# A change to a kernel

A Trainium2 kernel in Tile for eight cores. Each change is traced through the code before it is run; then its result is given, and at the end why.

## The inputs

From the reference program:

~~~python
kernel_name = 'mk_adj_ffn_d2_adj_256_c34b57'
~~~

The reference program's inputs, by name, type and shape, before any split over the cores:

~~~text
x: bfloat16 [3327, 256]
adj: bfloat16 [3327, 3327]
L0_gnn_W: bfloat16 [256, 256]
L0_ffn_Wg: bfloat16 [8, 256]
L0_ffn_bg: bfloat16 [8]
L0_ffn_W1: bfloat16 [8, 1024, 256]
L0_ffn_b1: bfloat16 [8, 1024]
L0_ffn_W2: bfloat16 [8, 256, 1024]
L0_ffn_b2: bfloat16 [8, 256]
L1_gnn_W: bfloat16 [256, 256]
L1_gnn_b: bfloat16 [256]
L1_ffn_ln_w: bfloat16 [256]
L1_ffn_ln_b: bfloat16 [256]
L1_ffn_W: bfloat16 [256, 256]
L1_ffn_b: bfloat16 [256]
~~~

## The kernel

This version passes the check below.

~~~python
import concourse.bass as bass
import concourse.tile as tile
from concourse import mybir
from concourse.masks import make_identity
ACT = mybir.ActivationFunctionType
ALU = mybir.AluOpType
AX = mybir.AxisListType
BF = mybir.dt.bfloat16
HF = mybir.dt.float16
ENG = mybir.EngineType
F32 = mybir.dt.float32
I32 = mybir.dt.int32
N = 3327
NP = 3328
CAP = 160
NS = 8 * CAP
NB = NS // 128
PAD = 3224
L = 416
T = 832
Q = 104
KT = 26
EPS = 1e-5
DSPLIT = 1664
RG = [list(range(8))]
MAGIC = 1594964096.0
K1 = -2.253598286535116
K0 = 2.2827170399537615
FFN_STEP = 3.6
FFN_GROUPS = ((0,), (1,), (2,), (3,))
FFN_ORDER = (
    (-1.171, "vT", 0), (-0.712, "tanh", 0), (-0.594, "I", 0), (0.001, "silu", 0), (0.15, "mean", 0), (0.916, "m2", 0),
    (0.998, "vT", 2), (1.125, "sq", 0), (1.131, "tanh", 2), (1.161, "u", 0), (1.198, "E2", 0), (1.393, "vT", 1),
    (1.422, "x", 0), (1.449, "ev", 0), (1.604, "seed", 0), (1.667, "z", 0), (1.691, "tanh", 1), (1.788, "I", 2),
    (1.887, "I", 1), (1.907, "silu", 2), (2.085, "dg", 0), (2.357, "mean", 2), (2.63, "silu", 1), (2.64, "m2", 2),
    (2.736, "u", 2), (2.788, "sq", 2), (2.801, "E2", 2), (2.801, "m2", 1), (2.834, "mean", 1), (2.921, "ev", 2),
    (2.976, "vT", 3), (2.982, "sq", 1), (2.984, "E2", 1), (3.042, "u", 1), (3.573, "tanh", 3), (3.601, "x", 2),
    (3.696, "I", 3), (3.739, "seed", 2), (3.756, "ev", 1), (3.785, "x", 1), (3.954, "z", 2), (4.061, "seed", 1),
    (4.235, "dg", 2), (4.28, "z", 1), (4.34, "silu", 3), (4.661, "dg", 1), (4.791, "m2", 3), (5.038, "mean", 3),
    (5.199, "sq", 3), (5.442, "E2", 3), (5.458, "u", 3), (5.548, "x", 3), (5.677, "ev", 3), (5.768, "seed", 3),
    (6.09, "z", 3), (6.274, "dg", 3),
)
def input_shard_spec():
    c = ("core_a", "core_b", "hbm")
    return {"L0_ffn_W1": (c, None, None), "L0_ffn_W2": (c, None, None)}
def kernel(tc, ins, outs):
    nc = tc.nc
    V, S_, G_, PE = nc.vector, nc.scalar, nc.gpsimd, nc.tensor
    out = outs[0]
    pid = nc.partition_id()
    off = pid * Q
    off3 = nc.s_assert_within(off + 3 * T - (pid + 1) // 8, 0, N - Q, skip_runtime_bounds_check_because="pid < 8")
    def mm(o, l, r, start, stop):
        PE.matmul(o, l, r, start=start, stop=stop, skip_group_check=True)
    def allgather(dst, src, pattern, **sizes):
        with tc.collective(replica_groups=RG, shared_outs=[dst], sems=1) as cc:
            inc = cc.remote_dma_broadcast_einops(
                dst, src, remote_sem=cc.sems[0], repeat=pattern, sizes=sizes or None)
            cc.wait_inc(cc.sems[0], inc, acquire=[dst])
    with tc.sbuf_pool(name="const", bufs=1) as C:
        S_.preload_act_table_set("silu_and_others")
        xl = C.tile([Q, 4, 256], BF, name="xl")
        x = ins["x"]
        AP_ = tc.sbuf_pool(name="apool", bufs=1)
        A_pool = AP_.__enter__()
        A = A_pool.tile([Q, 4, NP], BF, name="A")
        adj = ins["adj"]
        S_.dma_start(out=xl[:, 0:3, :], in_=x[0:3 * T, :].rearrange("(t c) d -> t c d", c=T)[:, bass.ds(off, Q), :]
                     .rearrange("t q d -> q t d"))
        S_.dma_start(out=xl[:, 3, :], in_=x[bass.ds(off3, Q), :])
        for t in range(4):
            o = off + t * T if t < 3 else off3
            nc.sync.dma_start(out=A[:, t, 0:PAD], in_=adj[bass.ds(o, Q), 0:PAD])
            nc.sync.dma_start(out=A[:, t, PAD + 1:NP], in_=adj[bass.ds(o, Q), PAD:N])
            G_.memset(A[:, t, PAD:PAD + 1], 0.0)
        WP_ = tc.sbuf_pool(name="wraw", bufs=1)
        WP = WP_.__enter__()
        ld = nc.sync.dma_start
        wsm = {}
        wsm["L0_gnn_W"] = WP.tile([128, 2, 256], BF, name="L0_gnn_Ws")
        ld(out=wsm["L0_gnn_W"][:], in_=ins["L0_gnn_W"].rearrange("(b p) d -> p b d", p=128))
        w1s = WP.tile([128, 8, 256], BF, name="w1s")
        w2s = WP.tile([128, 2, 1024], BF, name="w2s")
        ld(out=w1s[:], in_=ins["L0_ffn_W1"][0].rearrange("(b p) d -> p b d", p=128))
        ld(out=w2s[:], in_=ins["L0_ffn_W2"][0].rearrange("(b p) d -> p b d", p=128))
        wg = WP.tile([8, 256], BF, name="wg")
        ld(out=wg[:], in_=ins["L0_ffn_Wg"][:, :])
        bg = C.tile([1, 8], BF, name="bg")
        ld(out=bg[:], in_=ins["L0_ffn_bg"][None, :])
        b1s = WP.tile([64, 128], BF, name="b1s")
        ld(out=b1s[:], in_=ins["L0_ffn_b1"].rearrange("e (b p) -> (e b) p", p=128))
        b2 = C.tile([8, 256], BF, name="b2")
        ld(out=b2[:], in_=ins["L0_ffn_b2"][:, :])
        for nm in ("L1_gnn_W", "L1_ffn_W"):
            wsm[nm] = WP.tile([128, 2, 256], BF, name=nm + "s")
            ld(out=wsm[nm][:], in_=ins[nm].rearrange("(b p) d -> p b d", p=128))
        vec = WP.tile([128, 2, 2], BF, name="vec")
        ld(out=vec[:, 0, :], in_=ins["L1_gnn_b"].rearrange("(h p) -> p h", p=128))
        ld(out=vec[:, 1, :], in_=ins["L1_ffn_ln_b"].rearrange("(h p) -> p h", p=128))
        fb = C.tile([1, 256], BF, name="fb")
        ld(out=fb[:], in_=ins["L1_ffn_b"][None, :])
        lnw = WP.tile([128, 256], BF, name="lnw")
        ld(out=lnw[:], in_=ins["L1_ffn_ln_w"][None, :].broadcast_to([128, 256]))
        ib = C.tile([128, 128], BF, name="ib")
        make_identity(nc, ib[:])
        ih = C.tile([128, 128], HF, name="ih")
        V.tensor_copy(ih[:], ib[:])
        i01 = C.tile([128, 128], HF, name="i01")
        V.tensor_scalar(i01[:], ib[:], 0.01, None, ALU.mult)
        if32 = C.tile([128, 128], F32, name="if32")
        V.tensor_copy(if32[:], ib[:])
        oneb = C.tile([1, 128], BF, name="oneb")
        V.memset(oneb[:], 1.0)
        kc = C.tile([128, 2, 9], F32, name="kc")
        V.memset(kc[:], 0.0)
        V.memset(kc[:, :, 0], 1.0)
        V.memset(kc[:, :, 3], K1)
        V.memset(kc[:, :, 6], K0)
        class Rsqrt:
            def __init__(self, name, rows=Q, W=2, early=False):
                self.rows, self.W = rows, W
                self.sd = C.tile([rows, W, 9], F32, name="sd" + name)
                self.so = C.tile([rows, W, 9], F32, name="so" + name)
                (V if early else G_).memset(self.sd[:], 0.0)
                self.x = self.sd[:, :, 3:9].rearrange("q w (a b) -> q w a b", b=3)[:, :, :, 0]
                self.r = self.so[:, :, 7]
            def wide(self, ap):
                return ap[:, :, None].broadcast_to([self.rows, self.W, 2])
            def run(self):
                self.seed()
                self.scan()
            def seed(self):
                yo = self.sd[:].rearrange("q w (a b) -> q w a b", b=3)[:, :, :, 1:3]
                xi = self.sd[:, :, 3:4, None].broadcast_to([self.rows, self.W, 3, 2])
                V.tensor_scalar(yo.bitcast(I32), xi.bitcast(I32), -0.5, MAGIC, ALU.mult, ALU.add)
            def scan(self):
                f = "q w k -> q (w k)"
                V.tensor_tensor_scan(self.so[:].rearrange(f), self.sd[:].rearrange(f),
                                     kc[:self.rows, 0:self.W, :].rearrange(f), 0.0, ALU.mult, ALU.add)
            def at(self, i):
                return self.so[:, i, 7:8]
        WA = C.tile([128, 8, 4096], BF, name="WA")
        wown = C.tile([128, 4096], BF, name="wown")
        w0T = C.tile([128, 2, 256], BF, name="w0T")
        w1gT = C.tile([128, 2, 256], BF, name="w1gT")
        wfT = WP.tile([128, 2, 256], BF, name="wfT")
        wpT = C.tile([128, 2, 256], HF, name="wpT")
        wgT = C.tile([128, 2, 8], BF, name="wgT")
        b1 = C.tile([128, 64], F32, name="b1")
        cB = C.tile([128, 256], F32, name="cB")
        bcol = C.tile([128, 2], F32, name="bcol")
        AT = C.tile([128, KT, L], BF, name="AT")
        G = [C.tile([128, 13, 258], HF, name=f"G{H}") for H in range(2)]
        Sl = C.tile([Q, 4, 258], HF, name="Sl")
        mv = C.tile([Q, 4, 2], F32, name="mv")
        st = C.tile([Q, 4, 6], F32, name="st")
        dA = C.tile([Q, 4], F32, name="dA")
        dB = C.tile([Q, 4], F32, name="dB")
        dinv = C.tile([Q, 4], F32, name="dinv")
        rd = C.tile([Q, 4], F32, name="rd")
        x1 = C.tile([Q, 4, 256], F32, name="x1")
        rl = C.tile([Q, 4, 256], F32, name="rl")
        yt = C.tile([128, 2, 440], HF, name="yt")
        G_.memset(yt[:, :, 416:440], 0.0)
        srow = C.tile([1, 440], HF, name="srow")
        G_.memset(srow[:], 0.0)
        lT = C.tile([128, 2, 440], HF, name="lT")
        G_.memset(lT[:, :, 416:440], 0.0)
        comb = C.tile([Q, 4, 8], F32, name="comb")
        lh = C.tile([Q, 4, 256], HF, name="lh")
        rln = [Rsqrt(f"ln{H}", early=True) for H in range(2)]
        rdg = [Rsqrt(f"dg{H}", early=True) for H in range(2)]
        def ln_pair(src, H):
            for t in (2 * H, 2 * H + 1):
                V.bn_stats(st[:, t, :], src[:, t, :])
                V.bn_aggr(mv[:, t, :], st[:, t, :])
            V.tensor_scalar(rln[H].x, rln[H].wide(mv[:, 2 * H:2 * H + 2, 1]), EPS, None, ALU.add)
            rln[H].run()
        def share(H, width):
            with tc.collective(replica_groups=RG, shared_outs=[G[H][:]], sems=1) as cc:
                inc = 0
                for i in range(2):
                    inc += cc.remote_dma_broadcast_einops(
                        G[H][64 * i:64 * i + 64, :, 0:width], Sl[:, 2 * H + i, 0:width], remote_sem=cc.sems[0],
                        repeat="R (a b) f -> S (R a) b f", sizes=dict(a=8))
                cc.wait_inc(cc.sems[0], inc, acquire=[G[H][:]])
        PT_ = tc.psum_pool(name="psT", bufs=4)
        PT = PT_.__enter__()
        PS_ = tc.psum_pool(name="psA", bufs=1)
        PS = PS_.__enter__()
        for H in range(2):
            ln_pair(xl, H)
        junk = WP.tile([Q, DSPLIT], BF, name="junk")
        junkP = WP.tile([Q, NP - DSPLIT], BF, name="junkP")
        GRP = ((0, 9), (9, 18), (18, 26))
        hold = {}
        M_ = tc.manual_schedule(engines={ENG.PE, ENG.DVE})
        M_.__enter__()
        def row_sums(t):
            S_.activation(junk[:], A[:, t, 0:DSPLIT], ACT.Copy, accum_out=dA[:, t:t + 1])
            V.tensor_scalar(junkP[:], A[:, t, DSPLIT:NP], 1.0, 0.0, ALU.mult, ALU.add, accum_out=dB[:, t:t + 1])
        def at_transpose(t):
            for g, (k0, k1) in enumerate(GRP):
                pt = PT.tile([128, 9, Q], BF, name="pa", tag="pt")
                for k in range(k0, k1):
                    av = A[:, t, 1664 * (k // 13):1664 * (k // 13) + 1664].rearrange("q (p b) -> q b p", b=13)
                    PE.transpose(pt[:, k - k0, :], av[:, k % 13], ib[:Q, :Q])
                (S_.copy if g == 1 else V.tensor_copy)(AT[:, k0:k1, t * Q:(t + 1) * Q], pt[:, :k1 - k0, :])
        def scaled_rows(H):
            ts = slice(2 * H, 2 * H + 2)
            V.scalar_tensor_tensor(rdg[H].x, rdg[H].wide(dA[:, ts]), 1.0, rdg[H].wide(dB[:, ts]), ALU.add, ALU.add)
            rdg[H].run()
            V.tensor_tensor(rd[:, ts], rln[H].r, rdg[H].r, ALU.mult)
            for u in (2 * H, 2 * H + 1):
                V.tensor_scalar(Sl[:, u, 0:256], xl[:, u, :], mv[:, u, 0:1], rd[:, u:u + 1], ALU.subtract, ALU.mult)
            G_.tensor_copy(Sl[:, ts, 256:258], rdg[H].wide(rdg[H].r))
            G_.tensor_copy(dinv[:, ts], rdg[H].r)
            share(H, 258)
        row_sums(0)
        at_transpose(0)
        row_sums(1)
        scaled_rows(0)
        at_transpose(1)
        row_sums(2)
        at_transpose(2)
        row_sums(3)
        scaled_rows(1)
        at_transpose(3)
        itmp = C.tile([128, 160], I32, name="itmp")
        G_.iota(itmp[:, 0:CAP], [[1, CAP]], base=-2048, channel_multiplier=0)
        iotaS = C.tile([Q, CAP], HF, name="iotaS")
        G_.tensor_copy(iotaS[:], itmp[:Q, 0:CAP])
        itmp2 = C.tile([128, 128], I32, name="itmp2")
        G_.iota(itmp2[:], [[1, 128]], base=0, channel_multiplier=-1)
        U = C.tile([Q, Q], HF, name="U")
        G_.tensor_scalar(U[:], itmp2[:Q, :Q], 0.0, None, ALU.is_gt)
        ones = C.tile([Q, Q], HF, name="ones")
        G_.memset(ones[:], 1.0)
        itmp3 = C.tile([128, NB, 8], I32, name="itmp3")
        G_.iota(itmp3[:], [[128, NB], [-CAP, 8]], base=0, channel_multiplier=1)
        em = C.tile([128, NB, 8], F32, name="em")
        em2 = C.tile([128, NB, 8], F32, name="em2")
        G_.tensor_scalar(em[:], itmp3[:], 0.0, None, ALU.is_ge)
        G_.tensor_scalar(em2[:], itmp3[:], float(CAP), None, ALU.is_lt)
        G_.tensor_tensor(em[:], em[:], em2[:], ALU.mult)
        for i in range(4):
            pt = PT.tile([128, 8, 128], BF, name="pt", tag="pt")
            for j in range(8):
                b = (i % 2) * 8 + j
                if i < 2:
                    PE.transpose(pt[:, j, :], w1s[:, j, i * 128:(i + 1) * 128], ib[:])
                else:
                    PE.transpose(pt[:, j, :], w2s[:, b % 2, (b // 2) * 128:(b // 2 + 1) * 128], ib[:])
            (V.tensor_copy if i % 2 else S_.copy)(
                wown[:, i * 1024:(i + 1) * 1024], pt[:].rearrange("p a b -> p (a b)"))
        allgather(WA[:], wown[:], "R p f -> S p R f")
        mpos = WP.tile([Q, NP // Q], I32, name="mpos")
        G_.iota(mpos[:], [[1, NP // Q]], base=0, channel_multiplier=NP // Q)
        mrow = WP.tile([Q, NP // Q], F32, name="mrow")
        G_.tensor_scalar(mrow[:], mpos[:], float(PAD), None, ALU.is_equal)
        G_.tensor_scalar(mrow[:], mrow[:], -1.0, 1.0, ALU.mult, ALU.add)
        mdram = nc.dram_tensor("mask_dram", [NP], F32)
        G_.dma_start(out=mdram[:].rearrange("(p f) -> p f", p=Q), in_=mrow[:])
        mask = C.tile([Q, 4], F32, name="mask")
        G_.dma_start(out=mask[:], in_=mdram[:].rearrange("(t c) -> t c", t=4)[:, bass.ds(off, Q)].rearrange("t q -> q t"))
        ys = [PS.tile([128, L], F32, name=f"y{h}", tag=f"y{h}") for h in range(2)]
        hsl = (slice(0, 128), slice(128, 256))
        def agg_part(o, H, hs):
            for b in range(13):
                mm(o, G[H][:, b, hs], AT[:, 13 * H + b, :], H == 0 and b == 0, H == 1 and b == 12)
            if H == 0:
                for t in range(4):
                    mm(o[:, t * Q:(t + 1) * Q], Sl[:, t, hs], ih[:Q, :Q], False, False)
        def tr4(dst, src, idt, dt):
            pt = PT.tile([128, 2, 2, 128], dt, name="pw", tag="pt")
            for kh in range(2):
                for ob in range(2):
                    PE.transpose(pt[:, kh, ob, :], src[:, ob, kh * 128:(kh + 1) * 128], idt)
            V.tensor_copy(dst, pt[:].rearrange("p a b c -> p a (b c)"))
        tr4(w0T[:], wsm["L0_gnn_W"], ib[:], BF)
        pt = PT.tile([128, 2, 32], BF, name="pg", tag="pt")
        for kh in range(2):
            PE.transpose(pt[:, kh, 0:8], wg[:, kh * 128:(kh + 1) * 128], ib[:8, :8])
        V.tensor_copy(wgT[:], pt[:, :, 0:8])
        pt = PT.tile([128, 64], BF, name="pb", tag="pt")
        PE.transpose(pt[:], b1s[:], ib[:64, :64])
        V.tensor_copy(b1[:], pt[:])
        wps = WP.tile([128, 2, 256], F32, name="wps")
        wph = WP.tile([128, 2, 256], HF, name="wph")
        rm = WP.tile([128, 2], F32, name="rm")
        V.tensor_copy(bcol[:], vec[:, 0, :])
        for h in range(2):
            V.tensor_tensor(wps[:, h, :], wsm["L1_ffn_W"][:, h, :], lnw[:], ALU.mult)
        V.tensor_reduce(rm[:], wps[:], AX.X, ALU.add)
        V.tensor_scalar(rm[:], rm[:], 1.0 / 256, None, ALU.mult)
        for h in range(2):
            V.tensor_scalar(wph[:, h, :], wps[:, h, :], rm[:, h:h + 1], None, ALU.subtract)
        agg_part(ys[0][:], 0, hsl[0])
        tr4(w1gT[:], wsm["L1_gnn_W"], ib[:], BF)
        tr4(wfT[:], wsm["L1_ffn_W"], ib[:], BF)
        agg_part(ys[1][:], 0, hsl[1])
        tr4(wpT[:], wph, ih[:], HF)
        pc = PT.tile([128, 256], F32, name="pc", tag="pt")
        for kh in range(2):
            mm(pc[:], vec[:, 1, kh:kh + 1].broadcast_to([128, 128]), wfT[:, kh, :], kh == 0, False)
        mm(pc[:], oneb[:, :], fb[:, :], False, True)
        V.tensor_copy(cB[:], pc[:])
        agg_part(ys[0][:], 1, hsl[0])
        V.tensor_copy(yt[:, 0, 0:L], ys[0][:])
        agg_part(ys[1][:], 1, hsl[1])
        V.tensor_copy(yt[:, 1, 0:208], ys[1][:, 0:208])
        S_.copy(yt[:, 1, 208:L], ys[1][:, 208:L])
        M_.__exit__(None, None, None)
        md = C.tile([Q, 4], F32, name="md")
        for H in range(2):
            V.tensor_scalar(md[:, 2 * H:2 * H + 2], rdg[H].sd[:, :, 3], 0.0, None, ALU.is_gt)
        dinv2 = C.tile([Q, 4], F32, name="dinv2")
        V.tensor_tensor(dinv2[:], md[:], dinv[:], ALU.mult)
        V.tensor_tensor(md[:], dinv2[:], mask[:], ALU.mult)
        WP_.__exit__(None, None, None)
        AP_.__exit__(None, None, None)
        MP_ = tc.sbuf_pool(name="moe", bufs=1)
        MP = MP_.__enter__()
        def transpose_rows(src, dst, pool, tag):
            for t in src[1]:
                pt = pool.tile([128, 2, Q], HF, name="ptr", tag=tag)
                for kh in range(2):
                    PE.transpose(pt[:, kh, :], src[0][:, t, kh * 128:(kh + 1) * 128], ih[:Q, :Q])
                S_.copy(dst[:, :, t * Q:(t + 1) * Q], pt[:])
        if True:
            ps_p = []
            for t in range(4):
                p = PT.tile([128, 256], F32, name="p", tag="pt")
                for kh in range(2):
                    mm(p[:], yt[:, kh, t * Q:t * Q + 128], w0T[:, kh, :], kh == 0, kh == 1)
                ps_p.append(p)
            for H in range(2):
                for t in (2 * H, 2 * H + 1):
                    S_.activation(rl[:, t, :], ps_p[t][:Q, :], ACT.Relu, scale=dinv[:, t:t + 1])
                    V.tensor_tensor(x1[:, t, :], rl[:, t, :], xl[:, t, :], ALU.add)
                ln_pair(x1, H)
                for t in (2 * H, 2 * H + 1):
                    V.tensor_scalar(lh[:, t, :], x1[:, t, :], mv[:, t, 0:1], rln[H].at(t % 2), ALU.subtract, ALU.mult)
            for H in range(2):
                transpose_rows((lh, (2 * H, 2 * H + 1)), lT, PT, "pt")
            ps = PS.tile([1, L], F32, name="ps", tag="y0")
            for k in range(KT):
                mm(ps[:], G[k // 13][:, k % 13, 256:257], AT[:, k, :], k == 0, False)
            for t in range(4):
                mm(ps[:, t * Q:(t + 1) * Q], Sl[:, t, 256:257], ih[:Q, :Q], False, t == 3)
            V.tensor_copy(srow[:, 0:L], ps[:])
        PS_.__exit__(None, None, None)
        PT_.__exit__(None, None, None)
        PG_ = tc.psum_pool(name="psG", bufs=2)
        PG = PG_.__enter__()
        PO_ = tc.psum_pool(name="psO", bufs=1)
        PO = PO_.__enter__()
        gs = C.tile([Q, 4, 8], F32, name="gs")
        m8 = C.tile([Q, 4, 8], F32, name="m8")
        p = PG.tile([128, 4, 8], F32, name="pg2", tag="p")
        for t in range(4):
            for kh in range(2):
                mm(p[:, t, :], lT[:, kh, t * Q:t * Q + 128], wgT[:, kh, :], t == 0 and kh == 0, False)
            mm(p[:, t, :], oneb[:, :], bg[:, :], False, True)
        V.tensor_copy(gs[:], p[:Q])
        for t in range(4):
            V.max(m8[:, t, :], gs[:, t, :])
        sel = C.tile([Q, 4, 8], HF, name="sel")
        V.tensor_tensor(sel[:], gs[:], m8[:, :, 1:2].broadcast_to([Q, 4, 8]), ALU.is_ge)
        pr = PG.tile([Q, 40], F32, name="pr", tag="p")
        mm(pr[:, 0:32], U[:], sel[:].rearrange("q t e -> q (t e)"), True, False)
        for t in range(4):
            mm(pr[:, 8 * t + 8:40], ones[:], sel[:, t:t + 1, :].broadcast_to([Q, 4 - t, 8]), False, t == 3)
        slot = C.tile([Q, 4, 8], F32, name="slot")
        V.scalar_tensor_tensor(slot[:].rearrange("q t e -> q (t e)"), sel[:].rearrange("q t e -> q (t e)"), -2048.0,
                               pr[:, 0:32], ALU.mult, ALU.add)
        P = MP.tile([Q, 4, NS], HF, name="P")
        PTs = MP.tile([128, NB, 440], HF, name="PTs")
        G_.memset(PTs[:, :, 416:440], 0.0)
        xg = MP.tile([128, 2, NS], HF, name="xg")
        yT = MP.tile([128, 2, NS], HF, name="yT")
        yS = MP.tile([128, NB, 256], HF, name="yS")
        wsl = MP.tile([128, NB], F32, name="wsl")
        hT = [MP.tile([128, 8, CAP], HF, name=f"hT{i}") for i in range(2)]
        df = MP.tile([Q, 4], F32, name="df")
        th = MP.tile([Q, 4], F32, name="th")
        g12 = MP.tile([Q, 2, 4], F32, name="g12")
        c2 = MP.tile([Q, 4, 8], F32, name="c2")
        lt1 = MP.tile([Q, 4, 8], F32, name="lt1")
        ch = MP.tile([Q, 4, 8], HF, name="ch")
        cov = MP.tile([Q, 4, 8], F32, name="cov")
        chT = MP.tile([8, 440], HF, name="chT")
        G_.memset(chT[:], 0.0)
        cmax = C.tile([1, 1], F32, name="cmax")
        cint = C.tile([1, 1], I32, name="cint")
        def build(e):
            for t in range(4):
                eng = G_ if e > 1 and t == 3 else V
                eng.tensor_scalar(P[:, t, e * CAP:(e + 1) * CAP], iotaS[:], slot[:, t, e:e + 1], None, ALU.is_equal)
        def gather(c0, c1, early=False):
            for kh in range(2):
                pt = PG.tile([128, 512], F32, name="pgx", tag="p")
                for t in range(4):
                    mm(pt[:, 0:c1 - c0], lh[:, t, kh * 128:(kh + 1) * 128], P[:, t, c0:c1], t == 0, t == 3)
                (V.tensor_copy if kh and not early else S_.copy)(xg[:, kh, c0:c1], pt[:, 0:c1 - c0])
        def combine():
            V.tensor_tensor(df[:], m8[:, :, 1], m8[:, :, 0], ALU.subtract)
            S_.activation(th[:], df[:], ACT.Tanh, scale=0.5)
            V.tensor_scalar(g12[:, 0, :], th[:], -0.5, 0.5, ALU.mult, ALU.add)
            V.tensor_scalar(g12[:, 1, :], th[:], 0.5, 0.5, ALU.mult, ALU.add)
            b8 = lambda ap: ap.broadcast_to([Q, 4, 8])
            V.tensor_tensor(lt1[:], gs[:], b8(m8[:, :, 0:1]), ALU.is_lt)
            V.tensor_tensor(c2[:], lt1[:], sel[:], ALU.mult)
            V.tensor_tensor(c2[:], c2[:], b8(g12[:, 1, :, None]), ALU.mult)
            V.tensor_tensor(comb[:], gs[:], b8(m8[:, :, 0:1]), ALU.is_equal)
            V.tensor_tensor(comb[:], comb[:], b8(g12[:, 0, :, None]), ALU.mult)
            V.tensor_tensor(comb[:], comb[:], c2[:], ALU.add)
            V.tensor_copy(ch[:], comb[:])
            V.tensor_reduce(cmax[:], pr[0:1, 32:40], AX.X, ALU.max)
            V.tensor_copy(cint[:], cmax[:])
            V.scalar_tensor_tensor(cov[:], slot[:], float(CAP - 2048), comb[:], ALU.is_ge, ALU.mult)
        def combine_T():
            pt = PG.tile([128, 4, Q], HF, name="pct", tag="p")
            for t in range(4):
                PE.transpose(pt[:8, t, :], ch[:, t, :], ih[:Q, :Q])
            V.tensor_copy(chT[:, 0:L], pt[:8].rearrange("p t q -> p (t q)"))
        acc = [PO.tile([128, 2, 256], F32, name=f"acc{i}") for i in range(2)]
        def b2_term():
            for t in range(4):
                mm(acc[t // 2][:, t % 2, :], chT[:, t * Q:t * Q + 128], b2[:, :], t % 2 == 0, False)
        def slot_rows(b):
            bs = slice(b * 128, b * 128 + 128)
            pt = PG.tile([128, 4, Q], HF, name="ppt", tag="p")
            for t in range(4):
                PE.transpose(pt[:, t, :], P[:, t, bs], ih[:Q, :Q])
            (V.tensor_copy if b % 2 else S_.copy)(PTs[:, b, 0:L], pt[:].rearrange("p t q -> p (t q)"))
            pw = PG.tile([128, 8], F32, name="pwt", tag="p")
            for t in range(4):
                mm(pw[:], P[:, t, bs], ch[:, t, :], t == 0, t == 3)
            wj = MP.tile([128, 8], F32, name=f"wj{b}")
            V.tensor_tensor_reduce(wj[:], pw[:], em[:, b, :], 1.0, 0.0, ALU.mult, ALU.add, wsl[:, b:b + 1])
        with tc.psum_pool(name="psH", bufs=3) as PH, tc.psum_pool(name="psY", bufs=1) as PY:
            def hidden(e):
                h = hT[e % 2]
                for g0, g1 in ((0, 3), (3, 6), (6, 8)):
                    ph = PH.tile([128, 3, CAP], F32, name="ph", tag="ph")
                    for hb in range(g0, g1):
                        for kh in range(2):
                            c0 = kh * 1024 + hb * 128
                            mm(ph[:, hb - g0, :], WA[:, e, c0:c0 + 128], xg[:, kh, e * CAP:(e + 1) * CAP],
                               hb == g0 and kh == 0, kh == 1)
                    for hb in range(g0, g1):
                        bc = b1[:, e * 8 + hb:e * 8 + hb + 1]
                        if hb % 2 and e:
                            V.tensor_scalar(h[:, hb, :], ph[:, hb - g0, :], bc, 0.0, ALU.add, ALU.max)
                        else:
                            S_.activation(h[:, hb, :], ph[:, hb - g0, :], ACT.Relu, bias=bc)
            def out_T(e):
                h = hT[e % 2]
                py = PY.tile([128, 2, CAP], F32, name="py", tag="py")
                for dh in range(2):
                    for hb in range(8):
                        c0 = 2048 + hb * 256 + dh * 128
                        mm(py[:, dh, :], WA[:, e, c0:c0 + 128], h[:, hb, :], dh == 0 and hb == 0, hb == 7)
                S_.copy(yT[:, :, e * CAP:(e + 1) * CAP], py[:])
            def out_rows(b):
                pt = PG.tile([128, 2, 128], HF, name="pyt", tag="p")
                for dh in range(2):
                    PE.transpose(pt[:, dh, :], yT[:, dh, b * 128:(b + 1) * 128], ih[:])
                V.tensor_scalar(yS[:, b, :], pt[:].rearrange("p a c -> p (a c)"), wsl[:, b:b + 1], None, ALU.mult)
            def scatter(b):
                for t in range(4):
                    mm(acc[t // 2][:, t % 2, :], PTs[:, b, t * Q:t * Q + 128], yS[:, b, :], False, b == NB - 1)
            done = lambda e: (e + 1) * CAP // 128
            M_ = tc.manual_schedule(engines={ENG.PE, ENG.DVE})
            M_.__enter__()
            for e in range(8):
                build(e)
            combine()
            gather(0, 3 * CAP, True)
            rows_done = t_done = s_done = 0
            for i in range(11):
                if i < 8:
                    hidden(i)
                if i == 0:
                    gather(3 * CAP, 6 * CAP)
                if i == 1:
                    gather(6 * CAP, NS)
                    combine_T()
                    b2_term()
                if 0 <= i - 1 < 8:
                    out_T(i - 1)
                if 0 <= i - 1:
                    lim = done(min(i - 1, 7))
                    while rows_done < lim:
                        slot_rows(rows_done)
                        rows_done += 1
                if i >= 3:
                    while s_done < t_done:
                        scatter(s_done)
                        s_done += 1
                if i >= 2:
                    lim = done(min(i - 2, 7))
                    while t_done < lim:
                        out_rows(t_done)
                        t_done += 1
            M_.__exit__(None, None, None)
            assert s_done == NB
            for H in range(2):
                V.tensor_tensor(x1[:, 2 * H:2 * H + 2, :], acc[H][:Q], x1[:, 2 * H:2 * H + 2, :], ALU.add)
        PO_.__exit__(None, None, None)
        PG_.__exit__(None, None, None)
        cval = nc.values_load(cint[0:1, 0:1], min_val=0, max_val=L)
        with tc.If(cval > CAP):
            hbuf = [MP.tile([128, 440], HF, name=f"hb{i}") for i in range(2)]
            for hbt in hbuf:
                G_.memset(hbt[:, 416:440], 0.0)
            with tc.psum_pool(name="psH2", bufs=2) as PH, tc.psum_pool(name="psY2", bufs=2) as PY:
                for e in range(8):
                    y = [PY.tile([128, 2, 256], F32, name=f"ye{i}", tag=f"ye{i}") for i in range(2)]
                    for hb in range(8):
                        ph = PH.tile([128, L], F32, name="phd", tag="ph")
                        for kh in range(2):
                            c0 = kh * 1024 + hb * 128
                            mm(ph[:], WA[:, e, c0:c0 + 128], lT[:, kh, 0:L], kh == 0, kh == 1)
                        hcur = hbuf[hb % 2]
                        bc = b1[:, e * 8 + hb:e * 8 + hb + 1]
                        S_.activation(hcur[:, 0:L], ph[:], ACT.Relu, bias=bc)
                        w2 = WA[:, e, 2048 + hb * 256:2048 + (hb + 1) * 256]
                        for t in range(4):
                            mm(y[t // 2][:, t % 2, :], hcur[:, t * Q:t * Q + 128], w2,
                               hb == 0 and t % 2 == 0, hb == 7)
                    for t in range(4):
                        V.scalar_tensor_tensor(x1[:, t, :], y[t // 2][:Q, t % 2, :], cov[:, t, e:e + 1],
                                               x1[:, t, :], ALU.mult, ALU.add)
        MP_.__exit__(None, None, None)
        FP_ = tc.sbuf_pool(name="ffn", bufs=1)
        FP = FP_.__enter__()
        us = [FP.tile([128, 256], HF, name=f"us{c}") for c in range(4)]
        v0 = [FP.tile([Q, 256], HF, name=f"v0{c}") for c in range(4)]
        dg = [FP.tile([128, Q], HF, name=f"dg{c}") for c in range(4)]
        tt = [FP.tile([128, 2, Q], HF, name=f"t{c}") for c in range(4)]
        mt = [FP.tile([128, 2, 128], HF, name=f"m{c}") for c in range(4)]
        ms = [FP.tile([128, 2, 128], HF, name=f"ms{c}") for c in range(4)]
        xc = FP.tile([Q, 4, 256], F32, name="xc")
        ob = FP.tile([Q, 4, 256], BF, name="ob")
        og = [FP.tile([Q, 8, 256], BF, name=f"og{c}") for c in range(4)]
        mone = FP.tile([128, 1], HF, name="mone")
        G_.memset(mone[:], 1.0 / 256)
        sq = [FP.tile([Q, 2], F32, name=f"sq{g}") for g in range(4)]
        rv = [Rsqrt(f"v{g}", W=1) for g in range(4)]
        for c in range(4):
            G_.memset(mt[c][:], 0.0)
            G_.memset(ms[c][:], 0.0)
            G_.memset(dg[c][96:128, :], 1.0)
            G_.tensor_copy(us[c][96:128, :], cB[96:128, :])
        qrow = C.tile([1, 256], HF, name="qrow")
        wS = C.tile([128, 2, 256], HF, name="wS")
        rsm = C.tile([Q, 4], F32, name="rsm")
        PS_ = tc.psum_pool(name="psA2", bufs=1)
        PS = PS_.__enter__()
        PB_ = tc.psum_pool(name="psB2", bufs=4)
        PB = PB_.__enter__()
        ys = [PS.tile([128, L], F32, name=f"z{h}", tag=f"y{h}") for h in range(2)]
        for H in range(2):
            ts = slice(2 * H, 2 * H + 2)
            ln_pair(x1, H)
            V.tensor_tensor(rd[:, ts], rln[H].r, md[:, ts], ALU.mult)
            for t in (2 * H, 2 * H + 1):
                V.tensor_scalar(Sl[:, t, 0:256], x1[:, t, :], mv[:, t, 0:1], rd[:, t:t + 1], ALU.subtract, ALU.mult)
            share(H, 256)
        for H in range(2):
            ts = slice(2 * H, 2 * H + 2)
            V.tensor_tensor(rsm[:, ts], rln[H].r, mask[:, ts], ALU.mult)
            for t in (2 * H, 2 * H + 1):
                V.tensor_scalar(lh[:, t, :], x1[:, t, :], mv[:, t, 0:1], rsm[:, t:t + 1], ALU.subtract, ALU.mult)
            transpose_rows((lh, (2 * H, 2 * H + 1)), lT, PB, "p")
        M_ = tc.manual_schedule(engines={ENG.PE, ENG.DVE, ENG.Activation})
        M_.__enter__()
        zst = C.tile([128, 2, 6], F32, name="zst")
        zmv = C.tile([128, 2, 2], F32, name="zmv")
        for h in range(2):
            zt = PB.tile([128, L], F32, name=f"zt{h}", tag="p")
            for kh in range(2):
                mm(zt[:], w1gT[:, kh, h * 128:(h + 1) * 128], lT[:, kh, 0:L], kh == 0, kh == 1)
            V.bn_stats(zst[:, h, :], zt[:])
            V.bn_aggr(zmv[:, h, :], zst[:, h, :])
        zall = C.tile([128, 8, 4], F32, name="zall")
        allgather(zall[:], zmv[:].rearrange("p a b -> p (a b)"), "R p f -> S p R f")
        agg_part(ys[0][:], 0, hsl[0])
        agg_part(ys[1][:], 0, hsl[1])
        agg_part(ys[0][:], 1, hsl[0])
        zv = zall[:].rearrange("p r (h s) -> p h s r", s=2)
        e2 = C.tile([128, 2, 8], F32, name="e2")
        sm = C.tile([128, 2], F32, name="sm")
        sqz = C.tile([128, 2], F32, name="sqz")
        vr = C.tile([128, 2], F32, name="vr")
        rz = Rsqrt("z", rows=128)
        V.tensor_tensor(e2[:], zv[:, :, 0, :], zv[:, :, 0, :], ALU.mult)
        V.tensor_tensor(e2[:], e2[:], zv[:, :, 1, :], ALU.add)
        V.tensor_reduce(sm[:], zv[:, :, 0, :], AX.X, ALU.add)
        V.tensor_reduce(sqz[:], e2[:], AX.X, ALU.add)
        V.tensor_scalar(sm[:], sm[:], float(L) / N, None, ALU.mult)
        V.tensor_tensor(vr[:], sm[:], sm[:], ALU.mult)
        V.tensor_scalar(vr[:], vr[:], -float(N) / (N - 1), None, ALU.mult)
        V.scalar_tensor_tensor(vr[:], sqz[:], float(L) / (N - 1), vr[:], ALU.mult, ALU.add)
        V.tensor_scalar(rz.x, rz.wide(vr[:]), 0.0, None, ALU.max)
        rz.run()
        istd = C.tile([128, 2], F32, name="istd")
        V.tensor_tensor(istd[:], rz.r, rz.sd[:, :, 3], ALU.mult)
        V.tensor_scalar(istd[:], istd[:], 1e-6, None, ALU.add)
        V.reciprocal(istd[:], istd[:])
        V.tensor_tensor(sm[:], sm[:], bcol[:], ALU.add)
        V.tensor_tensor(sm[:], bcol[:], sm[:], ALU.subtract)
        V.tensor_tensor(sm[:], sm[:], istd[:], ALU.mult)
        pi = PS.tile([128, 256], F32, name="pi")
        pq = PS.tile([128, 256], F32, name="pq")
        for h in range(2):
            mm(pi[:, h * 128:(h + 1) * 128], istd[:, h:h + 1].broadcast_to([128, 128]), if32[:], h == 0, True)
            mm(pq[:, h * 128:(h + 1) * 128], sm[:, h:h + 1].broadcast_to([128, 128]), if32[:], h == 0, True)
        for kh in range(2):
            V.tensor_tensor(wS[:, kh, :], pi[:], w1gT[:, kh, :], ALU.mult)
        S_.copy(qrow[:], pq[0:1, :])
        S_.copy(yt[:, 0, 0:L], ys[0][:])
        agg_part(ys[1][:], 1, hsl[1])
        V.tensor_copy(yt[:, 1, 0:208], ys[1][:, 0:208])
        S_.copy(yt[:, 1, 208:L], ys[1][:, 208:L])
        pp = [PB.tile([128, 256], F32, name=f"p3{t}", tag="p") for t in range(4)]
        for t in range(4):
            mm(pp[t][:], srow[:, t * Q:t * Q + 128], qrow[:], True, False)
            mm(pp[t][:], yt[:, 0, t * Q:t * Q + 128], wS[:, 0, :], False, False)
        for t in range(4):
            mm(pp[t][:], yt[:, 1, t * Q:t * Q + 128], wS[:, 1, :], False, True)
        seq = []
        for t in range(4):
            seq += [(2.4 * t, lambda t=t: V.scalar_tensor_tensor(
                        x1[:, t, :], pp[t][:Q, :], dinv2[:, t:t + 1], x1[:, t, :], ALU.mult, ALU.add)),
                    (2.4 * t + 1, lambda t=t: V.bn_stats(st[:, t, :], x1[:, t, :])),
                    (2.4 * t + 2, lambda t=t: V.bn_aggr(mv[:, t, :], st[:, t, :])),
                    (2.4 * t + 2.7, lambda t=t: V.tensor_scalar(
                        rv[t].x, rv[t].wide(mv[:, t:t + 1, 1]), EPS, None, ALU.add)),
                    (2.4 * t + 3.3, lambda t=t: rv[t].seed()),
                    (2.4 * t + 3.9, lambda t=t: rv[t].scan()),
                    (2.4 * t + 4.5, lambda t=t: V.tensor_scalar(
                        v0[t][:], x1[:, t, :], mv[:, t, 0:1], rv[t].at(0), ALU.subtract, ALU.mult))]
        for _, f in sorted(seq, key=lambda a: a[0]):
            f()
        M_.__exit__(None, None, None)
        PB_.__exit__(None, None, None)
        PS_.__exit__(None, None, None)
        for c in range(4):
            G_.tensor_tensor(xc[:, c, :], x1[:, c, :], cB[:Q, :], ALU.add)
        with tc.psum_pool(name="psF", bufs=1) as PF:
            vk = [PF.tile([128, 512], F32, name=f"vk{c}") for c in range(4)]
            ukt = [PF.tile([128, 512], F32, name=f"uk{c}") for c in range(2)]
            uk = [ukt[c % 2][:, 256 * (c // 2):256 * (c // 2) + 256] for c in range(4)]
            mk = [PF.tile([128, 512], F32, name=f"mk{c}") for c in range(2)]
            def f_vT(it, c):
                for h in range(2):
                    hs = slice(h * 128, h * 128 + 128)
                    o = vk[c][:, h * Q:(h + 1) * Q]
                    if it == 0:
                        mm(o, v0[c][:, hs], ih[:Q, :Q], h == 0, False)
                    else:
                        mm(o, us[c][0:105, hs], dg[c][0:105, :], h == 0, False)
            def f_tanh(it, c):
                S_.activation(tt[c][:].rearrange("p h q -> p (h q)"), vk[c][:, 0:2 * Q], ACT.Tanh)
            def f_I(it, c):
                mm(vk[c][:, 0:2 * Q], i01[:], tt[c][:].rearrange("p h q -> p (h q)"), False, True)
            def f_silu(it, c):
                S_.activation(mt[c][:, :, 0:Q], vk[c][:, 0:2 * Q].rearrange("p (h q) -> p h q", h=2), ACT.Silu)
            def f_m2(it, c):
                V.tensor_tensor(ms[c][:, :, 0:Q], mt[c][:, :, 0:Q], mt[c][:, :, 0:Q], ALU.mult)
            def f_mean(it, c):
                for h in range(2):
                    mm(mk[c % 2][:, c // 2:c // 2 + 1], mt[c][:, h, :], mone[:], h == 0, h == 1)
            def f_E2(it, c):
                for h in range(2):
                    mm(vk[c][:, 208:209], ms[c][:, h, :], mone[:], False, h == 1)
            def f_u(it, c):
                for h in range(2):
                    mm(uk[c], mt[c][:, h, :], wpT[:, h, :], h == 0, h == 1)
            def f_ev(it, c):
                if it == 29:
                    return
                if 'AAAA'[c] == "A":
                    S_.copy(us[c][0:Q, :], uk[c][0:Q, :])
                else:
                    V.tensor_copy(us[c][0:Q, :], uk[c][0:Q, :])
            def f_sq(it, g):
                S_.square(sq[g][:, 0:1], mk[g % 2][:Q, g // 2:g // 2 + 1])
            def f_x(it, g):
                V.scalar_tensor_tensor(rv[g].x, vk[g][:Q, 208:209, None].broadcast_to([Q, 1, 2]), EPS,
                                       sq[g][:, 0:1, None].broadcast_to([Q, 1, 2]), ALU.add, ALU.subtract)
            def f_seed(it, g):
                rv[g].seed()
            def f_z(it, g):
                rv[g].scan()
            def f_dg(it, c):
                r = rv[c].at(0)
                if it < 29:
                    V.tensor_scalar(dg[c][0:Q, :], ih[:Q, :Q], r, None, ALU.mult)
                else:
                    V.scalar_tensor_tensor(ob[:, c, :], uk[c][0:Q, :], r, xc[:, c, :], ALU.mult, ALU.add)
            steps = dict(vT=f_vT, tanh=f_tanh, I=f_I, silu=f_silu, m2=f_m2, mean=f_mean, E2=f_E2, u=f_u,
                         ev=f_ev, sq=f_sq, x=f_x, seed=f_seed, z=f_z, dg=f_dg)
            with tc.manual_schedule():
                for _, it, kind, j in sorted((it * FFN_STEP + t, it, k, j) for it in range(30) for t, k, j in FFN_ORDER):
                    steps[kind](it, j)
            last = [j for _, k, j in sorted(FFN_ORDER) if k == "dg"]
            with tc.collective(replica_groups=RG, shared_outs=[og[c][:] for c in range(4)], sems=4) as cc:
                incs = [cc.remote_dma_broadcast_einops(og[c][:], ob[:, c, :], remote_sem=cc.sems[i],
                                                       repeat="R q f -> S q R f") for i, c in enumerate(last)]
                for i, c in enumerate(last):
                    cc.wait_inc(cc.sems[i], incs[i], acquire=[og[c][:]])
            for i, c in enumerate(last):
                dma = (nc.sync if i % 2 == 0 else S_).dma_start
                if c < 3:
                    dma(out=out[c * T:(c + 1) * T, :].rearrange("(R q) d -> q R d", q=Q), in_=og[c][:])
                else:
                    dma(out=out[c * T:PAD, :].rearrange("(R q) d -> q R d", q=Q), in_=og[c][:, 0:7, :])
                    dma(out=out[PAD:N, :], in_=og[c][1:Q, 7, :])
        FP_.__exit__(None, None, None)
~~~

## The check

Each version is built for the chip and then run in the instruction-level simulator with its race detector on. The run must end, and the outputs must be finite and agree with the reference within bounds. A version can fail by a data race, a semaphore race, a deadlock, NaN or inf, wrong values, a read of memory that it has not written, or a refusal by the build. The simulator fills memory that was never written with NaN and refuses most reads of bytes that still belong to an earlier tile. Tile gives a tile its slot at its first write; tiles of one tag take their slots in the order in which the code first writes them, while other ready work may be reordered; a deadlock over slots is found when the kernel is built.

## Change 1, to the kernel above

~~~diff
--- before.py
+++ after.py
@@ -101,6 +101,15 @@
         ld(out=fb[:], in_=ins["L1_ffn_b"][None, :])
         lnw = WP.tile([128, 256], BF, name="lnw")
         ld(out=lnw[:], in_=ins["L1_ffn_ln_w"][None, :].broadcast_to([128, 256]))
+        mpos = WP.tile([Q, NP // Q], I32, name="mpos")
+        G_.iota(mpos[:], [[1, NP // Q]], base=0, channel_multiplier=NP // Q)
+        mrow = WP.tile([Q, NP // Q], F32, name="mrow")
+        G_.tensor_scalar(mrow[:], mpos[:], float(PAD), None, ALU.is_equal)
+        G_.tensor_scalar(mrow[:], mrow[:], -1.0, 1.0, ALU.mult, ALU.add)
+        mdram = nc.dram_tensor("mask_dram", [NP], F32)
+        ld(out=mdram[:].rearrange("(p f) -> p f", p=Q), in_=mrow[:])
+        mask = C.tile([Q, 4], F32, name="mask")
+        ld(out=mask[:], in_=mdram[:].rearrange("(t c) -> t c", t=4)[:, bass.ds(off, Q)].rearrange("t q -> q t"))
         ib = C.tile([128, 128], BF, name="ib")
         make_identity(nc, ib[:])
         ih = C.tile([128, 128], HF, name="ih")
@@ -184,6 +193,8 @@
                         G[H][64 * i:64 * i + 64, :, 0:width], Sl[:, 2 * H + i, 0:width], remote_sem=cc.sems[0],
                         repeat="R (a b) f -> S (R a) b f", sizes=dict(a=8))
                 cc.wait_inc(cc.sems[0], inc, acquire=[G[H][:]])
+        PG_ = tc.psum_pool(name="psG", bufs=2)
+        PG = PG_.__enter__()
         PT_ = tc.psum_pool(name="psT", bufs=4)
         PT = PT_.__enter__()
         PS_ = tc.psum_pool(name="psA", bufs=1)
@@ -254,15 +265,6 @@
             (V.tensor_copy if i % 2 else S_.copy)(
                 wown[:, i * 1024:(i + 1) * 1024], pt[:].rearrange("p a b -> p (a b)"))
         allgather(WA[:], wown[:], "R p f -> S p R f")
-        mpos = WP.tile([Q, NP // Q], I32, name="mpos")
-        G_.iota(mpos[:], [[1, NP // Q]], base=0, channel_multiplier=NP // Q)
-        mrow = WP.tile([Q, NP // Q], F32, name="mrow")
-        G_.tensor_scalar(mrow[:], mpos[:], float(PAD), None, ALU.is_equal)
-        G_.tensor_scalar(mrow[:], mrow[:], -1.0, 1.0, ALU.mult, ALU.add)
-        mdram = nc.dram_tensor("mask_dram", [NP], F32)
-        G_.dma_start(out=mdram[:].rearrange("(p f) -> p f", p=Q), in_=mrow[:])
-        mask = C.tile([Q, 4], F32, name="mask")
-        G_.dma_start(out=mask[:], in_=mdram[:].rearrange("(t c) -> t c", t=4)[:, bass.ds(off, Q)].rearrange("t q -> q t"))
         ys = [PS.tile([128, L], F32, name=f"y{h}", tag=f"y{h}") for h in range(2)]
         hsl = (slice(0, 128), slice(128, 256))
         def agg_part(o, H, hs):
@@ -310,70 +312,99 @@
         agg_part(ys[1][:], 1, hsl[1])
         V.tensor_copy(yt[:, 1, 0:208], ys[1][:, 0:208])
         S_.copy(yt[:, 1, 208:L], ys[1][:, 208:L])
+        ps = PS.tile([1, L], F32, name="ps", tag="y0")
+        left = list(range(KT + 4))
+        def s_rows(n):
+            for _ in range(n):
+                k = left.pop(0)
+                if k < KT:
+                    mm(ps[:], G[k // 13][:, k % 13, 256:257], AT[:, k, :], k == 0, False)
+                else:
+                    t = k - KT
+                    mm(ps[:, t * Q:(t + 1) * Q], Sl[:, t, 256:257], ih[:Q, :Q], False, t == 3)
+        def row_transpose(t, pool, tag):
+            pt = pool.tile([128, 2, Q], HF, name="ptr", tag=tag)
+            for kh in range(2):
+                PE.transpose(pt[:, kh, :], lh[:, t, kh * 128:(kh + 1) * 128], ih[:Q, :Q])
+            (V.tensor_copy if t == 2 else S_.copy)(lT[:, :, t * Q:(t + 1) * Q], pt[:])
+        nmr = C.tile([Q, 4], F32, name="nmr")
+        gs = C.tile([Q, 4, 8], F32, name="gs")
+        m8 = C.tile([Q, 4, 8], F32, name="m8")
+        sel = C.tile([Q, 4, 8], HF, name="sel")
+        slot = C.tile([Q, 4, 8], F32, name="slot")
+        ps_p = []
+        for t in range(4):
+            p = PT.tile([128, 256], F32, name="p", tag="pt")
+            for kh in range(2):
+                mm(p[:], yt[:, kh, t * Q:t * Q + 128], w0T[:, kh, :], kh == 0, kh == 1)
+            ps_p.append(p)
+        for t in range(4):
+            S_.activation(rl[:, t, :], ps_p[t][:Q, :], ACT.Relu, scale=dinv[:, t:t + 1])
+            (V if t < 2 else G_).tensor_tensor(x1[:, t, :], rl[:, t, :], xl[:, t, :], ALU.add)
+        def norm_rows(H):
+            t0, t1 = 2 * H, 2 * H + 1
+            V.scalar_tensor_tensor(nmr[:, t1:t1 + 1], mv[:, t1, 0:1], -1.0, rln[H].at(1), ALU.mult, ALU.mult)
+            S_.activation(lh[:, t1, :], x1[:, t1, :], ACT.Identity, bias=nmr[:, t1:t1 + 1], scale=rln[H].at(1))
+            V.tensor_scalar(lh[:, t0, :], x1[:, t0, :], mv[:, t0, 0:1], rln[H].at(0), ALU.subtract, ALU.mult)
+        def stats(t):
+            V.bn_stats(st[:, t, :], x1[:, t, :])
+        def agg_stats(H):
+            for t in (2 * H, 2 * H + 1):
+                V.bn_aggr(mv[:, t, :], st[:, t, :])
+            V.tensor_scalar(rln[H].x, rln[H].wide(mv[:, 2 * H:2 * H + 2, 1]), EPS, None, ALU.add)
+        stats(0)
+        stats(1)
+        agg_stats(0)
+        stats(2)
+        rln[0].seed()
+        stats(3)
+        rln[0].scan()
+        norm_rows(0)
+        agg_stats(1)
+        rln[1].run()
+        norm_rows(1)
+        s_rows(12)
+        def gate(H):
+            p = PG.tile([128, 2, 8], F32, name="pg2", tag="p")
+            for t in (2 * H, 2 * H + 1):
+                for kh in range(2):
+                    mm(p[:, t % 2, :], lT[:, kh, t * Q:t * Q + 128], wgT[:, kh, :], t % 2 == 0 and kh == 0, False)
+                mm(p[:, t % 2, :], oneb[:, :], bg[:, :], False, True)
+            hs = slice(2 * H, 2 * H + 2)
+            if H == 0:
+                V.tensor_copy(gs[:, hs, :], p[:Q])
+            src = gs[:, hs, :] if H == 0 else p[:Q]
+            for t in range(2):
+                V.max(m8[:, 2 * H + t, :], src[:, t, :])
+            V.tensor_tensor(sel[:, hs, :], src, m8[:, hs, 1:2].broadcast_to([Q, 2, 8]), ALU.is_ge)
+            if H == 1:
+                V.tensor_copy(gs[:, hs, :], p[:Q])
+        row_transpose(0, PT, "pt")
+        row_transpose(1, PT, "pt")
+        s_rows(4)
+        gate(0)
+        s_rows(2)
+        row_transpose(2, PT, "pt")
+        row_transpose(3, PT, "pt")
+        s_rows(4)
+        gate(1)
+        s_rows(len(left))
+        S_.copy(srow[:, 0:L], ps[:])
+        pr = PG.tile([Q, 40], F32, name="pr", tag="p")
+        mm(pr[:, 0:32], U[:], sel[:].rearrange("q t e -> q (t e)"), True, False)
+        for t in range(4):
+            mm(pr[:, 8 * t + 8:40], ones[:], sel[:, t:t + 1, :].broadcast_to([Q, 4 - t, 8]), False, t == 3)
+        V.scalar_tensor_tensor(slot[:].rearrange("q t e -> q (t e)"), sel[:].rearrange("q t e -> q (t e)"), -2048.0,
+                               pr[:, 0:32], ALU.mult, ALU.add)
         M_.__exit__(None, None, None)
-        md = C.tile([Q, 4], F32, name="md")
-        for H in range(2):
-            V.tensor_scalar(md[:, 2 * H:2 * H + 2], rdg[H].sd[:, :, 3], 0.0, None, ALU.is_gt)
-        dinv2 = C.tile([Q, 4], F32, name="dinv2")
-        V.tensor_tensor(dinv2[:], md[:], dinv[:], ALU.mult)
-        V.tensor_tensor(md[:], dinv2[:], mask[:], ALU.mult)
+        PS_.__exit__(None, None, None)
+        PT_.__exit__(None, None, None)
         WP_.__exit__(None, None, None)
         AP_.__exit__(None, None, None)
         MP_ = tc.sbuf_pool(name="moe", bufs=1)
         MP = MP_.__enter__()
-        def transpose_rows(src, dst, pool, tag):
-            for t in src[1]:
-                pt = pool.tile([128, 2, Q], HF, name="ptr", tag=tag)
-                for kh in range(2):
-                    PE.transpose(pt[:, kh, :], src[0][:, t, kh * 128:(kh + 1) * 128], ih[:Q, :Q])
-                S_.copy(dst[:, :, t * Q:(t + 1) * Q], pt[:])
-        if True:
-            ps_p = []
-            for t in range(4):
-                p = PT.tile([128, 256], F32, name="p", tag="pt")
-                for kh in range(2):
-                    mm(p[:], yt[:, kh, t * Q:t * Q + 128], w0T[:, kh, :], kh == 0, kh == 1)
-                ps_p.append(p)
-            for H in range(2):
-                for t in (2 * H, 2 * H + 1):
-                    S_.activation(rl[:, t, :], ps_p[t][:Q, :], ACT.Relu, scale=dinv[:, t:t + 1])
-                    V.tensor_tensor(x1[:, t, :], rl[:, t, :], xl[:, t, :], ALU.add)
-                ln_pair(x1, H)
-                for t in (2 * H, 2 * H + 1):
-                    V.tensor_scalar(lh[:, t, :], x1[:, t, :], mv[:, t, 0:1], rln[H].at(t % 2), ALU.subtract, ALU.mult)
-            for H in range(2):
-                transpose_rows((lh, (2 * H, 2 * H + 1)), lT, PT, "pt")
-            ps = PS.tile([1, L], F32, name="ps", tag="y0")
-            for k in range(KT):
-                mm(ps[:], G[k // 13][:, k % 13, 256:257], AT[:, k, :], k == 0, False)
-            for t in range(4):
-                mm(ps[:, t * Q:(t + 1) * Q], Sl[:, t, 256:257], ih[:Q, :Q], False, t == 3)
-            V.tensor_copy(srow[:, 0:L], ps[:])
-        PS_.__exit__(None, None, None)
-        PT_.__exit__(None, None, None)
-        PG_ = tc.psum_pool(name="psG", bufs=2)
-        PG = PG_.__enter__()
         PO_ = tc.psum_pool(name="psO", bufs=1)
         PO = PO_.__enter__()
-        gs = C.tile([Q, 4, 8], F32, name="gs")
-        m8 = C.tile([Q, 4, 8], F32, name="m8")
-        p = PG.tile([128, 4, 8], F32, name="pg2", tag="p")
-        for t in range(4):
-            for kh in range(2):
-                mm(p[:, t, :], lT[:, kh, t * Q:t * Q + 128], wgT[:, kh, :], t == 0 and kh == 0, False)
-            mm(p[:, t, :], oneb[:, :], bg[:, :], False, True)
-        V.tensor_copy(gs[:], p[:Q])
-        for t in range(4):
-            V.max(m8[:, t, :], gs[:, t, :])
-        sel = C.tile([Q, 4, 8], HF, name="sel")
-        V.tensor_tensor(sel[:], gs[:], m8[:, :, 1:2].broadcast_to([Q, 4, 8]), ALU.is_ge)
-        pr = PG.tile([Q, 40], F32, name="pr", tag="p")
-        mm(pr[:, 0:32], U[:], sel[:].rearrange("q t e -> q (t e)"), True, False)
-        for t in range(4):
-            mm(pr[:, 8 * t + 8:40], ones[:], sel[:, t:t + 1, :].broadcast_to([Q, 4 - t, 8]), False, t == 3)
-        slot = C.tile([Q, 4, 8], F32, name="slot")
-        V.scalar_tensor_tensor(slot[:].rearrange("q t e -> q (t e)"), sel[:].rearrange("q t e -> q (t e)"), -2048.0,
-                               pr[:, 0:32], ALU.mult, ALU.add)
         P = MP.tile([Q, 4, NS], HF, name="P")
         PTs = MP.tile([128, NB, 440], HF, name="PTs")
         G_.memset(PTs[:, :, 416:440], 0.0)
@@ -391,6 +422,8 @@
         cov = MP.tile([Q, 4, 8], F32, name="cov")
         chT = MP.tile([8, 440], HF, name="chT")
         G_.memset(chT[:], 0.0)
+        md = C.tile([Q, 4], F32, name="md")
+        dinv2 = C.tile([Q, 4], F32, name="dinv2")
         cmax = C.tile([1, 1], F32, name="cmax")
         cint = C.tile([1, 1], I32, name="cint")
         def build(e):
@@ -477,7 +510,12 @@
             for e in range(8):
                 build(e)
             combine()
-            gather(0, 3 * CAP, True)
+            for H in range(2):
+                V.tensor_scalar(md[:, 2 * H:2 * H + 2], rdg[H].sd[:, :, 3], 0.0, None, ALU.is_gt)
+            V.tensor_tensor(dinv2[:], md[:], dinv[:], ALU.mult)
+            V.tensor_tensor(md[:], dinv2[:], mask[:], ALU.mult)
+            gather(0, CAP, True)
+            gather(CAP, 3 * CAP, True)
             rows_done = t_done = s_done = 0
             for i in range(11):
                 if i < 8:
@@ -574,7 +612,8 @@
             V.tensor_tensor(rsm[:, ts], rln[H].r, mask[:, ts], ALU.mult)
             for t in (2 * H, 2 * H + 1):
                 V.tensor_scalar(lh[:, t, :], x1[:, t, :], mv[:, t, 0:1], rsm[:, t:t + 1], ALU.subtract, ALU.mult)
-            transpose_rows((lh, (2 * H, 2 * H + 1)), lT, PB, "p")
+            for t in (2 * H, 2 * H + 1):
+                row_transpose(t, PB, "p")
         M_ = tc.manual_schedule(engines={ENG.PE, ENG.DVE, ENG.Activation})
         M_.__enter__()
         zst = C.tile([128, 2, 6], F32, name="zst")
~~~

### Trace

1. Hunks in order.
 - The mask build (`mpos`, `mrow`, `mdram`, `mask`) moves up to the loads, and its two DMAs go from `G_` to `nc.sync`.
 - `psG` (2 banks, tag "p") opens before `psT` and `psA`.
 - The old mask block is removed.
 - The projection, LayerNorm, row transposes, gate, `ps` row sums, `pr` and `slot` move inside the first manual schedule of PE and DVE. The gate is split into `gate(0)` and `gate(1)` with `p` of [128, 2, 8], and `row_transpose` replaces `transpose_rows`.
 - `md` and `dinv2` are created later and computed after `combine()`.
 - The first gather is split at `CAP`.
 - The later transposes call `row_transpose(t, PB, "p")`.

2. Mask: does the DRAM round trip keep its order? `mrow` is written by `G_`, then `ld(out=mdram...)` reads it and the second `ld` reads `mdram`. The Trainium skill says that two DMAs on one queue are not ordered by the queue, so the completion must be waited on. Tile generates the waits from tracked accesses, and both DMAs name `mdram`, so a read-after-write pair is recorded. `WP` is open and `off` is known there. No cast takes place, F32 to F32, so the sync queue is legal. This closes.

3. PSUM room. First phase: psG 2, psT 4 and psA 2 (tags y0, y1) make 8 banks. The largest "pt" tile is 8 x 128 x 2 = 2048 bytes. Second phase: psG 2, psO 2, psH 3 and psY 1 make 8. `psA` and `psT` close above `psG`, and `psO` closes before `psG`, so the nesting holds.

4. Slots under manual order. The four `p` tiles of the projection take the four "pt" slots. `row_transpose(0)` needs the first of them back, and its reader is the Relu activation on ScalarE, which needs only `p` and `dinv`. `ps` takes "y0" after `V.tensor_copy(yt[:, 0, 0:L], ys[0][:])`, written earlier. `gate(0)` and `gate(1)` take the two "p" slots, and `pr` needs that of `gate(0)`, whose readers on VectorE come before. No cycle is seen.

5. Row sums: `left` has 26 + 4 = 30 entries. The calls take 12, 4, 2 and 4, together 22, then `len(left)` = 8. Entry 0 has start true, and entry 29 has t = 3 and stop true. The order is unchanged from the old loop, so the sum is complete before `S_.copy(srow[:, 0:L], ps[:])`.

6. LayerNorm: `stats(0)`, `stats(1)`, `agg_stats(0)`, seed and scan follow each other on VectorE, and `at(0)` and `at(1)` match t0 and t1. `nmr` = mean x -1 x rstd is written before the Identity activation, giving x x rstd - mean x rstd, the same value as subtract then multiply. x1 for t = 2, 3 is made on GpSimd from `rl` and `xl`, both in SBUF, so that is legal.

7. Who writes `lT` before `gate(0)` reads it? The gate's stationary operand is `lT[:, kh, t * Q:t * Q + 128]`, 128 columns from t x 104. Writers before it: `G_.memset(lT[:, :, 416:440], 0.0)` and the copies `lT[:, :, t * Q:(t + 1) * Q]` of the row transposes. For t = 0 the read is columns 0 to 127: transposes 0 and 1 write 0 to 207, so this is covered. For t = 1 the read is columns 104 to 231. Columns 208 to 231 belong to transpose 2.

8. Has transpose 2 happened by then? The code writes `row_transpose(0, PT, "pt")`, `row_transpose(1, PT, "pt")`, `s_rows(4)`, `gate(0)`, `s_rows(2)`, `row_transpose(2, PT, "pt")`. PE runs in written order inside the manual schedule, so the gate's matmul for t = 1 is issued before the transposes that make the data for t = 2. The copy of t = 2 is on VectorE, behind `gate(0)`'s own VectorE work, and it is also a write after the gate's read. So no schedule places it earlier.

9. Could columns 208 to 231 hold something older? `lT` is a tile of `C` with bufs=1, made once. Its only earlier write is the memset of 416 to 439; the previous version's `transpose_rows` is gone, and this is the first pass over it. The 24 columns x 2 halves x 128 partitions have never been written and hold the NaN fill.

10. Does it matter, given that only `p[:Q]` is read? Stationary column j becomes output partition j, so columns 208 to 231 make partitions 104 to 127 of `p[:, 1, :]`, which nobody reads. The gate's values in rows 0 to 103 stay finite, so the outputs would not show it. Yet the matmul itself reads the unwritten bytes, and the check lists such a read as a failure. The kernel zeroes columns 416 to 439 of `lT` and of `yt` for the same 128-wide reads at t = 3, which covers the last block only. Before the change all four transposes preceded the gate.

11. `gate(1)`: t = 2 reads 208 to 335 and t = 3 reads 312 to 439; transposes 2 and 3 and the memset cover both. The later `zt` reads only 0 to 415.

12. `gate` operands: with H = 1, `V.max` and `is_ge` read `p` in PSUM with `m8` in SBUF, one PSUM input, which is allowed. `gs` is filled afterwards and before `combine()`.

13. Later places. `md` uses `rdg[H].sd` and `dinv`, both in `C`, and is read only after the MoE. The gathers of 160 and 320 columns fit 512. `row_transpose` in the second half uses `PB` tag "p" with four slots, and each tile is released by its copy.

14. Weighing: one fault is met on every schedule, the read of `lT` columns 208 to 231 by `gate(0)` at t = 1, before anything writes them. The remaining changes close. The NaN it would pull in stays in unread partitions, so the forecast is a read of never-written memory rather than bad output; some doubt stays over whether the simulator reports it as NaN on the way or lets the unread rows go.

Verdict before the run: it reads memory that it has not written, or goes out of bounds (chance of passing: 14 in 100).

### Result

The version read memory that it had not written, or went out of bounds.

~~~text
concourse.bass_interp.WorkerFailure: Worker process crashed during simulation: 1 (exit code 1), 2 (exit code 1), 5 (exit code 1), 6 (exit code 1), 8 (exit code 1)
Worker 1 raised RuntimeError: Attempt to read data for sbuf tensor lT_204 (id: 53) accessed memory that's partially uninitialized
(The other workers' errors are in this exception's `raised`, and on stderr.)
~~~

## Trying a fix

Steps 7 to 9 found this. The message's `lT_204` (id: 53) is `lT`, likely at `gate(0)`, t = 1, whose columns 208 to 231 are unwritten. Worker 1's text is printed; those of workers 2, 5, 6 and 8 are not. Widening the early memset keeps the split gate's order.

~~~diff
--- before.py
+++ after.py
@@ -175,5 +175,5 @@
         G_.memset(srow[:], 0.0)
         lT = C.tile([128, 2, 440], HF, name="lT")
-        G_.memset(lT[:, :, 416:440], 0.0)
+        G_.memset(lT[:, :, 208:440], 0.0)
         comb = C.tile([Q, 4, 8], F32, name="comb")
         lh = C.tile([Q, 4, 256], HF, name="lh")
~~~

Columns 208 to 439 hold zeros before `gate(0)`, and transposes 0 and 1 supply 0 to 207, so its reads are covered. Transposes 2 and 3 overwrite 208 to 415 before `gate(1)`, and Tile orders those copies after the memset. The patch adds no tile or bank. The remaining risk is a second fault behind the crash, perhaps in the moved mask DMAs or the longer manual schedule, so a pass is likely but not certain. Chance of passing: 87 in 100.

The patched version passed the check.

The run confirms that writing columns 208 to 231 of `lT` before `gate(0)` closes the fault, and the check found no second fault behind it; it was not run on a chip. The patch cures the fault and keeps the split gate. It adds only a wider early memset. The copy of t = 2 still waits for the gate's read of those zeros. Writing `row_transpose(2, PT, "pt")` ahead of `gate(0)` would also cover the read; that was not run.

## Why change 1 failed

The rule is the check's own: a matmul's read of memory that the version has not written fails, whether or not the results made from it are used. What protected these lines before the change was order: all four row transposes preceded the gate, so every 128-wide read was covered. On a chip the stale columns would reach only output partitions 104 to 127, and the code reads `p[:Q]` alone, so the patch changes no value that the kernel uses.

The trace in hindsight. Steps 7 to 9 decided it. Step 8's remark that the copy of t = 2 sits on VectorE behind `gate(0)`'s own VectorE work is true, since VectorE is in the manual schedule too. The finding stands without it, because that copy depends on transposes that PE issues after the gate's matmuls. The doubt in step 14, whether the simulator would let the unread rows go, is settled: it refuses the read itself. The pass of the patched version also agrees with step 10: the values in partitions 104 to 127 of `p` do not matter, since zeros serve in place of the data for t = 2.

To carry over. When a consumer is split and moved ahead of part of its producers, compare the full width of each operand read, padding columns included, with what has been written by then, even if the extra results are never used.
